# A change to a kernel

A Trainium2 kernel in raw Bass. Each change is traced through the code before it is run; then its result is given, and at the end why.

## The inputs

From the reference program:

~~~python
kernel_name = 'mk_cond_resid_d4_seqx_r4_8ca259'
~~~

The reference program's inputs, by name, type and shape:

~~~text
x: float32 [64, 64, 512]
itok_B_0_3: int32 [64]
itok_B_0_6: int32 [64]
itok_B_0_7: int32 [64]
itok_B_1_198: int32 [64]
L0_cond_W_base: float32 [512, 512]
L0_cond_Wt: float32 [512, 512]
L0_cond_A: float32 [4, 16, 512]
L0_cond_B_w: float32 [4, 512, 16]
L0_cond_Wp: float32 [512, 512]
L0_cond_scaling: float32 [4]
L1_cond_W: float32 [512, 512]
L1_cond_A: float32 [8, 16, 512]
L1_cond_Bm: float32 [8, 512, 16]
L1_cond_scalings: float32 [8]
L2_cond_weights: float32 [8, 64, 64]
L3_cond_weights: float32 [200, 64, 64]
~~~

## The kernel

This version passes the check below. Parts that the changes do not touch are left out, as marked.

~~~python
from contextlib import ExitStack
import concourse.bass as bass
from concourse import mybir
ALU = mybir.AluOpType
ACT = mybir.ActivationFunctionType
F32 = mybir.dt.float32
F32R = mybir.dt.float32r
I32 = mybir.dt.int32
PART = 128
BATCH = 64
SEQ = 64
D = 512
RANK = 16
E0 = 4
E1 = 8
E2 = 8
E3 = 200
KC = D // PART
PAIRS = BATCH * SEQ // PART
QUAD = 4
QUADS = PAIRS // QUAD
R0 = E0 * RANK
R1 = E1 * RANK
T0_ROWS = E1 * R0
ZR = 4 * RANK
def p_slot(i):
    return QUAD * (i & 1)
def wait(eng, sem, value):
    if not isinstance(value, int) or value > 0:
        eng.wait_ge(sem, value)
# ... lines 31 to 38 stand in the diff
        ident = sb("ident", [PART, PART])
        ident2 = sb("ident2", [PART, SEQ])
        owner = sb("owner", [PART, E1])
        ids = sb("ids", [PART, 4, BATCH], I32)
        code_part = sb("code_part", [1, 3, BATCH], I32)
        ef_code = sb("ef_code", [1, PAIRS], I32)
        g_code = sb("g_code", [1, QUADS], I32)
# ... lines 46 to 55 stand in the diff
        b1_sb = sb("b1_sb", [PART, E1, KC, RANK])
# ... lines 57 to 93 stand in the diff
        p_ps = ctx.enter_context(nc.psum_tensor("p_ps", [PART, D], F32))
        bank = [y_ps[0][:, 0:D], y_ps[0][:, D:], y_ps[1][:, 0:D], y_ps[1][:, D:],
                o_ps[0][:, :], o_ps[1][:, :], z_ps[:, :], p_ps[:, :]]
# ... lines 97 to 109 stand in the diff
        setup_act = sem("setup_act")
        setup_dve = sem("setup_dve")
        table_out = sem("table_out")
        iota_set, code_step, code_set, rows_set = sem("iota_set"), sem("code_step"), sem("code_set"), sem("rows_set")
        w2_placed = sem("w2_placed")
        p_done, ph_set, pl_set = sem("p_done"), sem("ph_set"), sem("pl_set")
        x_in = [sem(f"x_in{h}") for h in range(2)]
        xh_set, xl_set = sem("xh_set"), sem("xl_set")
        y_done, yh_set, yl_set = sem("y_done"), sem("yh_set"), sem("yl_set")
        rest_set = sem("rest_set")
        u_placed = sem("u_placed")
        z_done, zh_set, zl_set = sem("z_done"), sem("zh_set"), sem("zl_set")
        v_in = [sem(f"v_in{u}") for u in range(QUAD)]
        o_done, o_set = sem("o_done"), sem("o_set")
        o_out = [sem(f"o_out{h}") for h in range(2)]
# ... lines 125 to 151 stand in the diff
                             x_rows[:, bass.ds(QUAD * i + 2 * h, 2), :]).then_inc(x_in[h], 16)
            def store(i, h):
                sp.wait_ge(o_set, QUAD * i + 2 * h + 2)
                sp.dma_start(out_rows[:, bass.ds(QUAD * i + 2 * h, 2), :],
                             o_sb[:, 2 * h:2 * h + 2, :]).then_inc(o_out[h], 16)
            for h in range(2):
                load(0, h)
            sp.wait_ge(code_set, 1)
            def fetch_v(i, u):
                wait(sp, o_done, QUAD * (i - 1) + u + 1)
                code = sp.value_load(ef_code[0:1, bass.ds(QUAD * i + u, 1)], min_val=0, max_val=(E0 * E1) ** 2 - 1)
                for b in range(2):
                    ef = (code >> (5 * b)) & (E0 * E1 - 1)
                    f = (code >> (5 * b + 2)) & (E1 - 1)
                    for part, row in ((0, ef * RANK), (1, f * RANK + T0_ROWS)):
                        to = 32 * b + 16 * part
                        sp.dma_start(v_sel[u][to:to + RANK, :, :].rearrange("p h d -> p (h d)").bitcast(F32),
                                     v_table[bass.ds(row, RANK), :]).then_inc(v_in[u], 16)
            sp.wait_ge(setup_dve, DVE_DONE["v1_low"])
            sp.dma_start(v_table[T0_ROWS:, :],
                         v1_parts[:, :, :].rearrange("p h d -> p (h d)").bitcast(F32)).then_inc(table_out, 16)
            for n in range(E1 // 2):
                sp.wait_ge(setup_dve, DVE_DONE[f"t0_{n}_low"])
# ... lines 175 to 181 stand in the diff
                for h in range(2):
                    if not last:
                        load(i + 1, h)
# ... lines 185 to 189 left out
            with sp.Fori(1, QUADS - 1) as i:
                turn(i)
            turn(QUADS - 1, last=True)
            for h in range(2):
                sp.wait_ge(o_out[h], 16 * QUADS)
        @block.gpsimd
        def _(pool):
            nc.gpsimd.iota(lane[:, :], pattern=[[0, PAIRS]], base=0, channel_multiplier=1).then_inc(iota_set, 1)
            nc.gpsimd.memset(ident[:, :], 0.0).then_inc(ones_set, 1)
            nc.gpsimd.memset(owner[:, :], 1.0).then_inc(ones_set, 1)
            pool.wait_ge(ones_set, 2)
            nc.gpsimd.affine_select(out=ident[:, :], in_=ident[:, :], compare_op=ALU.not_equal, fill=1.0,
                                    base=0, pattern=[[-1, PART]], channel_multiplier=1).then_inc(ident_set, 1)
            nc.gpsimd.affine_select(out=owner[:, :], in_=owner[:, :], compare_op=ALU.is_ge, fill=0.0,
                                    base=0, pattern=[[-RANK, E1]], channel_multiplier=1).then_inc(ones_set, 1)
            pool.wait_ge(ones_set, 3)
            nc.gpsimd.affine_select(out=owner[:, :], in_=owner[:, :], compare_op=ALU.is_ge, fill=0.0,
                                    base=RANK - 1, pattern=[[RANK, E1]], channel_multiplier=-1).then_inc(ident_set, 1)
            for t in w2_diag:
# ... lines 209 to 222 stand in the diff
                    for part, e in ((0, (code >> (5 * b)) & (E0 - 1)), (1, ((code >> (5 * b + 2)) & (E1 - 1)) + E0)):
                        col = 32 * b + 16 * part
                        nc.gpsimd.tensor_copy(
# ... lines 226 to 231 stand in the diff
                place_u(0, u)
            def turn(i, last=False):
                for u in range(QUAD):
                    if not (last and u >= 2):
                        pool.wait_ge(z_done, QUAD * i + u + 1)
                        place_u(i + (u + 2) // QUAD, (u + 2) % QUAD)
            turn(0)
            with pool.Fori(1, QUADS - 1) as i:
                turn(i)
# ... lines 241 to 252 stand in the diff
            def read(name, dst, src):
# ... lines 254 to 277 stand in the diff
                wait(act, y_done, QUAD * i + u - 1)
                nc.scalar.activation(xh[u % 2][:, :], x_raw[:, u, :], ACT.Copy).then_inc(xh_set, 1)
            def high_y(i, u):
# ... lines 281 to 283 left out
                nc.scalar.activation(yh[u % 2][:, :, :],
                                     y_ps[u % 2][:, :].rearrange("p (k h t) -> p h k t", k=KC, h=2)[:, 0],
                                     ACT.Copy).then_inc(yh_set, 1)
            def high_p(i):
                act.wait_ge(p_done, i + 1)
                wait(act, y_done, QUAD * (i - 1))
                for b in range(2):
                    rows = slice(SEQ * b, SEQ * b + SEQ)
                    nc.scalar.activation(p_mix[rows, bass.ds(p_slot(i), QUAD), 0, rows],
                                         p_ps[rows, 0:QUAD * SEQ].rearrange("p (n d) -> p n d", d=SEQ),
                                         ACT.Copy).then_inc(ph_set, 1)
            def copy_out(i, u):
                act.wait_ge(o_done, QUAD * i + u + 1)
                wait(act, o_out[u // 2], 16 * i)
                nc.scalar.activation(o_sb[:, u, :], o_ps[u % 2][:, :], ACT.Copy).then_inc(o_set, 1)
            def step(i, u, last):
# ... lines 300 to 304 left out
                for b in range(2):
                    rows, toks = slice(ZR // 2 * b, ZR // 2 * b + ZR // 2), slice(SEQ * b, SEQ * b + SEQ)
                    nc.scalar.activation(zh[u % 2][rows, toks], z_ps[rows, toks], ACT.Copy).then_inc(zh_set, 1)
                if not (last and u >= QUAD - 2):
                    split_x(i, u + 2)
# ... lines 310 to 319 stand in the diff
            with act.Fori(1, QUADS - 1) as i:
                for u in range(QUAD):
                    step(i, u, False)
# ... lines 323 to 325 left out
        def _(dve):
            def link(ins):
                steps[0] += 1
# ... lines 329 to 334 stand in the diff
                half = slice(SEQ * b, SEQ * b + SEQ)
                link(nc.vector.tensor_scalar(lane64[half, :], lane[half, :], float(-SEQ * b), None, ALU.add))
                last = nc.vector.scalar_tensor_tensor(
                    out=w3_rows[half, :], in0=ids[half, 3, :].rearrange("p (j b) -> p b j", b=2)[:, b],
                    scalar=float(SEQ), in1=lane64[half, :], op0=ALU.mult, op1=ALU.add)
# ... lines 340 to 342 left out
            link(nc.vector.scalar_tensor_tensor(out=code_part[:, 0, :], in0=ids[0:1, 1, :], scalar=float(E0),
                                                in1=ids[0:1, 0, :], op0=ALU.mult, op1=ALU.add))
            ef = code_part[:, 0, :].rearrange("p (j b) -> p b j", b=2)
            link(nc.vector.scalar_tensor_tensor(out=ef_code[:, :], in0=ef[:, 1], scalar=float(E0 * E1),
                                                in1=ef[:, 0], op0=ALU.mult, op1=ALU.add))
            src, n, step_of = ids[0:1, 2, :], BATCH // 2, float(E2)
            for to in (code_part[:, 1, 0:BATCH // 2], code_part[:, 2, 0:BATCH // 4], g_code[:, :]):
                two = src.rearrange("p (j b) -> p b j", b=2)
                last = nc.vector.scalar_tensor_tensor(out=to, in0=two[:, 1], scalar=step_of, in1=two[:, 0],
                                                      op0=ALU.mult, op1=ALU.add)
                src, step_of = to, step_of * step_of
                if to.shape[1] > QUADS:
# ... lines 355 to 418 stand in the diff
                wait(dve, y_done, QUAD * i + u - 1)
                nc.vector.tensor_tensor(xl[u % 2][:, :], x_raw[:, u, :], xh[u % 2][:, :].bitcast(F32),
                                        ALU.subtract).then_inc(xl_set, 1)
            def low_y(i, u):
# ... lines 423 to 426 left out
                rest = y_rest[u % 2][:, :].rearrange("p (k t) -> p k t", k=KC)
                nc.vector.tensor_tensor(rest, y[:, 0], yh[u % 2][:, :, :].bitcast(F32),
                                        ALU.subtract).then_inc(rest_set, 1)
                dve.wait_ge(rest_set, QUAD * i + u + 1)
                nc.vector.tensor_tensor(yl[u % 2][:, :, :], y[:, 1], rest, ALU.add).then_inc(yl_set, 1)
            def low_p(i):
                dve.wait_ge(ph_set, 2 * (i + 1))
                wait(dve, y_done, QUAD * (i - 1))
                for b in range(2):
                    rows = slice(SEQ * b, SEQ * b + SEQ)
                    now = p_mix[rows, bass.ds(p_slot(i), QUAD), :, rows].rearrange("p n h d -> p h n d")
                    nc.vector.tensor_tensor(now[:, 1],
                                            p_ps[rows, 0:QUAD * SEQ].rearrange("p (n d) -> p n d", d=SEQ),
# ... lines 440 to 446 stand in the diff
            def place_w2(i):
                wait(dve, p_done, i)
                code = dve.value_load(g_code[0:1, bass.ds(i, 1)], min_val=0, max_val=E2 ** (2 * QUAD) - 1)
                for u in range(QUAD):
                    for b in range(2):
                        g = (code >> (3 * (2 * u + b))) & (E2 - 1)
                        rows = slice(SEQ * b, SEQ * b + SEQ)
                        nc.vector.tensor_copy(w2_diag[u][rows, rows],
                                              w2T[rows, bass.ds(g, 1), :].rearrange("p a c -> p (a c)")
                                              ).then_inc(w2_placed, 1)
            def step(i, u, last):
# ... lines 458 to 464 left out
                for b in range(2):
                    rows, toks = slice(ZR // 2 * b, ZR // 2 * b + ZR // 2), slice(SEQ * b, SEQ * b + SEQ)
                    nc.vector.tensor_tensor(zl[u % 2][rows, toks], z_ps[rows, toks],
                                            zh[u % 2][rows, toks].bitcast(F32), ALU.subtract).then_inc(zl_set, 1)
                if not (last and u >= QUAD - 2):
                    split_x(i, u + 2)
                if u == 1 and not last:
# ... lines 472 to 482 stand in the diff
            with dve.Fori(1, QUADS - 1) as i:
                for u in range(QUAD):
                    step(i, u, False)
            for u in range(QUAD):
                step(QUADS - 1, u, True)
# ... lines 488 to 504 stand in the diff
                                               w1_sb[:, o, PART * k:PART * k + PART], ident[:, :])
                last.then_inc(setup_ps, 1)
            pe.wait_ge(wp_in, 16)
            for s in range(KC):
                for o in range(KC):
                    last = nc.tensor.transpose(bank_of(f"wpT_{s}")[:, PART * o:PART * o + PART],
                                               wp_sb[:, o, s::KC], ident[:, :])
                last.then_inc(setup_ps, 1)
            pe.wait_ge(a1_in, 16)
            free_bank("a1T")
            for k in range(KC):
# ... lines 516 to 584 stand in the diff
                wait(pe, pl_set, 2 * i)
                for u in range(QUAD):
                    last = mm(p_ps[:, SEQ * u:SEQ * u + SEQ], w2_diag[u][:, :],
                              w3_all[:, bass.ds(QUAD * i + u, 1), :].rearrange("p a d -> p (a d)"), True, True)
                last.then_inc(p_done, 1)
            def mix(i, u):
                i, u = i + u // QUAD, u % QUAD
                pe.wait_ge(xl_set, QUAD * i + u + 1)
                wait(pe, yl_set, QUAD * i + u - 1)
                if u == 0:
                    pe.wait_ge(pl_set, 2 * (i + 1))
                both = p_mix[:, bass.ds(p_slot(i) + u, 1), :, :].rearrange("p a h d -> p (a h d)")
                for k in range(KC):
                    at = 2 * PART * k
                    cols = slice(PART * k, PART * k + PART)
                    mm(y_ps[u % 2][:, at:at + 2 * PART], xh[u % 2][:, cols], both, True, False)
                    last = mm(y_ps[u % 2][:, at:at + PART], xl[u % 2][:, cols],
                              p_mix[:, bass.ds(p_slot(i) + u, 1), 0, :].rearrange("p a d -> p (a d)"), False, True)
                last.then_inc(y_done, 1)
            def step(i, u, last):
                if u == 1 and not last:
                    token_mix(i + 1)
                if not (last and u == QUAD - 1):
                    mix(i, u + 1)
# ... lines 609 to 612 left out
                z = z_ps[0:ZR, 0:PART]
                for k in range(KC):
                    mm(z, u_sel[n][:, 0, k, :], yh[n][:, k, :], k == 0, False)
                    mm(z, u_sel[n][:, 0, k, :], yl[n][:, k, :], False, False)
                    done = mm(z, u_sel[n][:, 1, k, :], yh[n][:, k, :], False, k == KC - 1)
# ... lines 618 to 634 stand in the diff
                for u in range(QUAD):
                    step(i, u, False)
# ... lines 637 to 656 left out
~~~

## The check

Each version is built for the chip and then run in the instruction-level simulator with its race detector on. The run must end, and the outputs must be finite and agree with the reference within bounds. A version can fail by a data race, a semaphore race, a deadlock, NaN or inf, wrong values, a read of memory that it has not written, or a refusal by the build. The simulator fills memory that was never written with NaN and refuses most reads of bytes that still belong to an earlier tile.

## Change 1, to the kernel above

~~~diff
--- before.py
+++ after.py
@@ -31,8 +31,8 @@
 def build(nc, x, e0_ids, e1_ids, e2_ids, e3_ids, w_base, w_t, a0, b0, w_p, s0, w1, a1, b1, s1, w2, w3, out):
     ctx = ExitStack()
     with ctx:
-        def sb(name, shape, dt=F32):
-            return ctx.enter_context(nc.sbuf_tensor(name, shape, dt))
+        def sb(name, shape, dt=F32, of=ctx):
+            return of.enter_context(nc.sbuf_tensor(name, shape, dt))
         def sem(name):
             return ctx.enter_context(nc.semaphore(name))
         v_table = nc.dram_tensor("v_table", [T0_ROWS + R1, 2 * D], F32, kind="Internal").ap()
@@ -46,10 +46,33 @@
         lane = sb("lane", [PART, PAIRS], I32)
         lane64 = sb("lane64", [PART, PAIRS], I32)
         w3_rows = sb("w3_rows", [PART, PAIRS], I32)
-        wb_sb = sb("wb_sb", [PART, KC, D])
-        wt_sb = sb("wt_sb", [PART, KC, D])
-        wp_sb = sb("wp_sb", [PART, KC, D])
-        w1_sb = sb("w1_sb", [PART, KC, D])
+        first = ExitStack()
+        w1_sb = sb("w1_sb", [PART, KC, D], of=first)
+        wp_sb = sb("wp_sb", [PART, KC, D], of=first)
+        first.close()
+        t0_parts = sb("t0_parts", [PART, E1 // 2, 2, D], F32R, of=first)
+        first.close()
+        o_sb = sb("o_sb", [PART, QUAD, D])
+        yh = [sb(f"yh{n}", [PART, KC, PART], F32R) for n in range(2)]
+        yl = [sb(f"yl{n}", [PART, KC, PART], F32R) for n in range(2)]
+        second = ExitStack()
+        wb_sb = sb("wb_sb", [PART, KC, D], of=second)
+        wt_sb = sb("wt_sb", [PART, KC, D], of=second)
+        second.close()
+        xh = [sb(f"xh{n}", [PART, D], F32R) for n in range(2)]
+        xl = [sb(f"xl{n}", [PART, D], F32R) for n in range(2)]
+        y_rest = [sb(f"y_rest{n}", [PART, D]) for n in range(2)]
+        u_sel = [sb(f"u_sel{n}", [PART, 2, KC, ZR], F32R) for n in range(2)]
+        third = ExitStack()
+        wpT = sb("wpT", [PART, 2, KC, D], F32R, of=third)
+        third.close()
+        g01 = sb("g01", [PART, 2, KC, D], F32R)
+        fourth = ExitStack()
+        wt = sb("wt", [PART, 2, KC, D], F32R, of=fourth)
+        fourth.close()
+        v_sel = [sb(f"v_sel{u}", [PART, 2, D], F32R) for u in range(QUAD)]
+        wb = sb("wb", [PART, 2, KC, D], F32R)
+        g1 = sb("g1", [PART, 2, KC, D], F32R)
         a0_sb = sb("a0_sb", [R0, D])
         a1_sb = sb("a1_sb", [PART, D])
         b0_sb = sb("b0_sb", [PART, E0, KC, RANK])
@@ -57,37 +80,29 @@
         s0_sb = sb("s0_sb", [PART, E0])
         s1_sb = sb("s1_sb", [PART, E1])
         w2_sb = sb("w2_sb", [PART, E2 // 2, SEQ])
-        b0_by = sb("b0_by", [PART, KC, E0, RANK])
+        b0_by = sb("b0_by", [PART, 2, KC, E0, RANK], F32R)
+        b0_now = sb("b0_now", [PART, KC, E0, RANK])
         b1_by = sb("b1_by", [PART, KC, E1, RANK])
-        g1 = sb("g1", [PART, KC, D])
-        wpT = sb("wpT", [PART, KC, D])
-        a0T = sb("a0T", [PART, KC, R0])
-        a1T = sb("a1T", [PART, KC, R1])
-        v0T = sb("v0T", [PART, KC, 2, R0])
+        a0T = sb("a0T", [PART, 2, KC, R0], F32R)
+        a1T = sb("a1T", [PART, 2, KC, R1], F32R)
+        v0 = sb("v0", [R0, D])
+        v0T = sb("v0T", [PART, 2, KC, 2, R0], F32R)
+        u0T = sb("u0T", [R0, D])
+        gu1T = sb("gu1T", [PART, D])
         v1 = sb("v1", [PART, D])
         v1_parts = sb("v1_parts", [PART, 2, D], F32R)
-        cross = sb("cross", [PART, E1, R0])
+        cross_all = sb("cross_all", [PART, E1, R0])
+        cross = sb("cross", [PART, 2, E1, R0], F32R)
         v0g1 = sb("v0g1", [PART, D])
         t0_sum = sb("t0_sum", [PART, 2, D])
-        t0_parts = sb("t0_parts", [PART, E1 // 2, 2, D], F32R)
-        gh = sb("gh", [PART, KC, D], F32R)
-        gl = sb("gl", [PART, KC, D], F32R)
         u_tab = sb("u_tab", [PART, 2, KC, E0 + E1, RANK], F32R)
         w2T = sb("w2T", [PART, E2, SEQ])
         w3_all = sb("w3_all", [PART, PAIRS, SEQ])
         p_mix = sb("p_mix", [PART, 2 * QUAD, 2, PART], F32R)
         w2_diag = [sb(f"w2_diag{u}", [PART, PART]) for u in range(QUAD)]
         x_raw = sb("x_raw", [PART, QUAD, D])
-        xh = [sb(f"xh{n}", [PART, D], F32R) for n in range(2)]
-        xl = [sb(f"xl{n}", [PART, D], F32R) for n in range(2)]
-        yh = [sb(f"yh{n}", [PART, KC, PART], F32R) for n in range(2)]
-        yl = [sb(f"yl{n}", [PART, KC, PART], F32R) for n in range(2)]
-        y_rest = [sb(f"y_rest{n}", [PART, D]) for n in range(2)]
-        u_sel = [sb(f"u_sel{n}", [PART, 2, KC, ZR], F32R) for n in range(2)]
         zh = [sb(f"zh{n}", [PART, PART], F32R) for n in range(2)]
         zl = [sb(f"zl{n}", [PART, PART], F32R) for n in range(2)]
-        v_sel = [sb(f"v_sel{u}", [PART, 2, D], F32R) for u in range(QUAD)]
-        o_sb = sb("o_sb", [PART, QUAD, D])
         y_ps = [ctx.enter_context(nc.psum_tensor(f"y_ps{n}", [PART, 2 * D], F32)) for n in range(2)]
         o_ps = [ctx.enter_context(nc.psum_tensor(f"o_ps{n}", [PART, D], F32)) for n in range(2)]
         z_ps = ctx.enter_context(nc.psum_tensor("z_ps", [PART, D], F32))
@@ -97,13 +112,13 @@
         ones_set = sem("ones_set")
         ident_set = sem("ident_set")
         ident2_set = sem("ident2_set")
-        zero_set = sem("zero_set")
+        zero_set, v_zero = sem("zero_set"), sem("v_zero")
         ids_in = sem("ids_in")
         a1_in, w1_in, wb_in = sem("a1_in"), sem("w1_in"), sem("wb_in")
         a0_in, wt_in, wp_in = sem("a0_in"), sem("wt_in"), sem("wp_in")
         b0_in, b1_in, w2_in = sem("b0_in"), sem("b1_in"), sem("w2_in")
-        w3_in = sem("w3_in")
-        wb_plus = sem("wb_plus")
+        w3_in = [sem(f"w3_in{n}") for n in range(2)]
+        w1_plus, wb_plus = sem("w1_plus"), sem("wb_plus")
         b_scaled = sem("b_scaled")
         w3_plus = sem("w3_plus")
         setup_ps = sem("setup_ps")
@@ -125,27 +140,30 @@
         x_rows = x.rearrange("(n b) s d -> n (b s) d", b=2).rearrange("n p d -> p n d")
         out_rows = out.rearrange("(n b) s d -> n (b s) d", b=2).rearrange("n p d -> p n d")
         w3_flat = w3.rearrange("e c d -> (e c) d")
-        ORDER = ["g1_0", "g1_1", "g1_2", "g1_3", "wpT_0", "wpT_1", "wpT_2", "wpT_3",
-                 "a1T", "v1", "v0T", "cross", "v0g1", "t0_0", "t0_1", "t0_2", "t0_3",
-                 "w2T", "a0T", "u0", "gu1", "g01_0", "g01_1", "g01_2", "g01_3"]
-        ACT_STEPS = ["g1_0", "g1_1", "g1_2", "g1_3", "wpT_0", "wpT_1", "wpT_2", "wpT_3",
-                     "a1T", "v1", "v1_high", "v0g1", "t0_0_high", "t0_1_high", "t0_2_high", "t0_3_high",
-                     "u0", "gu1", "g01_0", "g01_1", "g01_2", "g01_3"]
-        DVE_STEPS = ["g1_0", "g1_1", "g1_2", "g1_3", "v1_low", "v0T", "cross",
+        ORDER = {"g1_0": 0, "g1_1": 1, "g1_2": 2, "g1_3": 3, "wpT_0": 4, "wpT_1": 5, "wpT_2": 6, "wpT_3": 7,
+                 "a1T": 0, "a0T": 1, "w2T": 2, "v1": 3, "v0": 4, "gu1T": 5, "v0T": 6, "u0T": 7,
+                 "v0g1": 0, "cross": 1, "gu1": 2, "u0": 3, "t0_0": 4, "t0_1": 5, "t0_2": 6, "t0_3": 7,
+                 "g01_0": 4, "g01_1": 5, "g01_2": 6, "g01_3": 2}
+        ACT_STEPS = ["g1_0", "g1_1", "g1_2", "g1_3", "wb_high", "wpT_0", "wpT_1", "wpT_2", "wpT_3",
+                     "a1T", "a0T", "b0_high", "v1", "v1_high", "wt_high", "v0", "gu1T", "v0T", "u0T",
+                     "v0g1", "cross_high", "gu1", "u0", "t0_0_high", "t0_1_high", "t0_2_high", "t0_3_high",
+                     "g01_0", "g01_1", "g01_2", "g01_3"]
+        DVE_STEPS = ["g1_0", "g1_1", "g1_2", "g1_3", "wb_low", "wpT_0", "wpT_1", "wpT_2", "wpT_3",
+                     "a1T", "a0T", "b0_low", "w2T_0", "w2T", "v1_low", "wt_low", "v0T", "cross", "cross_low", "gu1", "u0",
                      "t0_0", "t0_1", "t0_0_low", "t0_2", "t0_1_low", "t0_3", "t0_2_low", "t0_3_low",
-                     "w2T_0", "w2T", "a0T", "u0", "gu1", "g01_0", "g01_1", "g01_2", "g01_3"]
+                     "g01_0", "g01_1", "g01_2", "g01_3"]
         ACT_DONE = {name: n + 1 for n, name in enumerate(ACT_STEPS)}
         DVE_DONE = {name: n + 1 for n, name in enumerate(DVE_STEPS)}
         place = {name: n for n, name in enumerate(ORDER)}
         def bank_of(name):
-            return bank[place[name] % 8]
+            return bank[ORDER[name]]
         block = ctx.enter_context(nc.Block())
         @block.sync
         def _(sp):
             sp.dma_start(w1_sb[:, :, :], w1.rearrange("(c p) d -> p c d", p=PART)).then_inc(w1_in, 16)
             sp.dma_start(wp_sb[:, :, :], w_p.rearrange("(c p) d -> p c d", p=PART)).then_inc(wp_in, 16)
+            sp.dma_start(wb_sb[:, :, :], w_base.rearrange("(c p) d -> p c d", p=PART)).then_inc(wb_in, 16)
             sp.dma_start(wt_sb[:, :, :], w_t.rearrange("(c p) d -> p c d", p=PART)).then_inc(wt_in, 16)
-            sp.dma_start(wb_sb[:, :, :], w_base.rearrange("(c p) d -> p c d", p=PART)).then_inc(wb_in, 16)
             def load(i, h):
                 wait(sp, xl_set, QUAD * (i - 1) + 2 * h + 2)
                 sp.dma_start(x_raw[:, 2 * h:2 * h + 2, :],
@@ -175,7 +193,7 @@
                 sp.dma_start(v_table[PART * n:PART * n + PART, :],
                              t0_parts[:, n, :, :].rearrange("p h d -> p (h d)").bitcast(F32)).then_inc(table_out, 16)
             sp.wait_ge(table_out, 16 * (1 + E1 // 2))
-            sp.wait_ge(zero_set, 13)
+            sp.wait_ge(v_zero, QUAD)
             for u in range(QUAD):
                 fetch_v(0, u)
             def turn(i, last=False):
@@ -209,14 +227,12 @@
                 nc.gpsimd.memset(t[:, :], 0.0).then_inc(zero_set, 1)
             for t in zh + zl:
                 nc.gpsimd.memset(t[:, :].bitcast(F32), 0.0).then_inc(zero_set, 1)
-            for t in v_sel:
-                nc.gpsimd.memset(t[:, :, :].bitcast(F32), 0.0).then_inc(zero_set, 1)
             nc.gpsimd.memset(p_mix[:, :, :, :].bitcast(F32), 0.0).then_inc(zero_set, 1)
             pool.wait_ge(rows_set, 1)
             for j in range(PAIRS):
                 pool.indirect_dma_start(
                     out=w3_all[:, j, :], out_offset=None, in_=w3_flat,
-                    in_offset=bass.IndirectOffsetOnAxis(ap=w3_rows[:, j:j + 1], axis=0)).then_inc(w3_in, 16)
+                    in_offset=bass.IndirectOffsetOnAxis(ap=w3_rows[:, j:j + 1], axis=0)).then_inc(w3_in[min(j // QUAD, 1)], 16)
             def place_u(i, u):
                 code = pool.value_load(ef_code[0:1, bass.ds(QUAD * i + u, 1)], min_val=0, max_val=(E0 * E1) ** 2 - 1)
                 for b in range(2):
@@ -226,6 +242,9 @@
                             u_sel[u % 2][:, :, :, col:col + RANK],
                             u_tab[:, :, :, bass.ds(e, 1), :].rearrange("p h k a r -> p h k (a r)")
                         ).then_inc(u_placed, 1)
+            pool.wait_ge(setup_ps, place["u0T"] + 1)
+            for t in v_sel:
+                nc.gpsimd.memset(t[:, :, :].bitcast(F32), 0.0).then_inc(v_zero, 1)
             pool.wait_ge(code_set, 1)
             pool.wait_ge(setup_dve, DVE_DONE["gu1"])
             for u in range(2):
@@ -241,12 +260,12 @@
             turn(QUADS - 1, last=True)
         @block.scalar
         def _(act):
-            for n, t in enumerate((e0_ids, e1_ids, e2_ids, e3_ids)):
-                act.dma_start(ids[:, n, :], t.partition_broadcast(PART)).then_inc(ids_in, 16)
             act.dma_start(b0_sb[:, :, :, :], b0.rearrange("e (p s) r -> p e s r", s=KC)).then_inc(b0_in, 16)
             act.dma_start(s0_sb[:, :], s0.partition_broadcast(PART)).then_inc(b0_in, 16)
             act.dma_start(b1_sb[:, :, :, :], b1.rearrange("e (p s) r -> p e s r", s=KC)).then_inc(b1_in, 16)
             act.dma_start(s1_sb[:, :], s1.partition_broadcast(PART)).then_inc(b1_in, 16)
+            for n, t in enumerate((e0_ids, e1_ids, e2_ids, e3_ids)):
+                act.dma_start(ids[:, n, :], t.partition_broadcast(PART)).then_inc(ids_in, 16)
             act.dma_start(a1_sb[:, :], a1.rearrange("f r d -> (f r) d")).then_inc(a1_in, 16)
             act.dma_start(a0_sb[:, :], a0.rearrange("e r d -> (e r) d")).then_inc(a0_in, 16)
             act.dma_start(w2_sb[:, :, :], w2.rearrange("(n g) c d -> (g c) n d", g=2)).then_inc(w2_in, 16)
@@ -254,24 +273,36 @@
                 act.wait_ge(setup_ps, place[name] + 1)
                 nc.scalar.activation(dst, src, ACT.Copy).then_inc(setup_act, 1)
             for k in range(KC):
-                read(f"g1_{k}", g1[:, k, :], bank_of(f"g1_{k}"))
-            for k in range(KC):
-                read(f"wpT_{k}", wpT[:, k, :], bank_of(f"wpT_{k}"))
-            read("a1T", a1T[:, :, :].rearrange("p k r -> p (k r)"), bank_of("a1T"))
+                read(f"g1_{k}", g1[:, 0, k, :], bank_of(f"g1_{k}"))
+            act.wait_ge(wb_plus, KC)
+            nc.scalar.activation(wb[:, 0, :, :], wb_sb[:, :, :], ACT.Copy).then_inc(setup_act, 1)
+            for k in range(KC):
+                read(f"wpT_{k}", wpT[:, 0, k, :], bank_of(f"wpT_{k}"))
+            read("a1T", a1T[:, 0, :, :].rearrange("p k r -> p (k r)"), bank_of("a1T"))
+            read("a0T", a0T[:, 0, :, :].rearrange("p k r -> p (k r)"), bank_of("a0T")[:, 0:KC * R0])
+            act.wait_ge(b_scaled, 1)
+            nc.scalar.activation(b0_by[:, 0, :, :, :], b0_now[:, :, :, :], ACT.Copy).then_inc(setup_act, 1)
             read("v1", v1[:, :].rearrange("p (n s) -> p s n", s=KC),
                  bank_of("v1").rearrange("p (s n) -> p s n", s=KC))
             act.wait_ge(setup_act, ACT_DONE["v1"])
             nc.scalar.activation(v1_parts[:, 0, :], v1[:, :], ACT.Copy).then_inc(setup_act, 1)
+            act.wait_ge(wt_in, 16)
+            nc.scalar.activation(wt[:, 0, :, :], wt_sb[:, :, :], ACT.Copy).then_inc(setup_act, 1)
+            read("v0", v0[:, :], bank_of("v0")[0:R0, :])
+            read("gu1T", gu1T[:, :], bank_of("gu1T"))
+            read("v0T", v0T[:, 0, :, :, :], bank_of("v0T")[:, 0:KC * R0].rearrange("p (k r) -> p k r", k=KC)
+                 .unsqueeze(2).to_broadcast([PART, KC, 2, R0]))
+            read("u0T", u0T[:, :], bank_of("u0T")[0:R0, :])
             read("v0g1", v0g1[:, :], bank_of("v0g1"))
+            act.wait_ge(setup_dve, DVE_DONE["cross"])
+            nc.scalar.activation(cross[:, 0, :, :], cross_all[:, :, :], ACT.Copy).then_inc(setup_act, 1)
+            read("gu1", u_tab[:, 0, :, E0:, :].rearrange("p k e r -> p k (e r)"),
+                 bank_of("gu1").rearrange("p (k r) -> p k r", k=KC))
+            read("u0", u_tab[:, 0, :, 0:E0, :].rearrange("p k e r -> p k (e r)"),
+                 bank_of("u0")[:, 0:KC * R0].rearrange("p (k r) -> p k r", k=KC))
             for n in range(E1 // 2):
                 act.wait_ge(setup_dve, DVE_DONE[f"t0_{n}"])
                 nc.scalar.activation(t0_parts[:, n, 0, :], t0_sum[:, n % 2, :], ACT.Copy).then_inc(setup_act, 1)
-            read("u0", u_tab[:, 0, :, 0:E0, :].rearrange("p k e r -> p k (e r)"),
-                 bank_of("u0")[:, 0:KC * R0].rearrange("p (k r) -> p k r", k=KC))
-            read("gu1", u_tab[:, 0, :, E0:, :].rearrange("p k e r -> p k (e r)"),
-                 bank_of("gu1").rearrange("p (k r) -> p k r", k=KC))
-            for k in range(KC):
-                read(f"g01_{k}", gh[:, k, :], bank_of(f"g01_{k}"))
             def split_x(i, u):
                 i, u = i + u // QUAD, u % QUAD
                 act.wait_ge(x_in[u // 2], 16 * (i + 1))
@@ -310,10 +341,14 @@
                 if u == 1 and not last:
                     high_p(i + 1)
                 copy_out(i, u)
-            act.wait_ge(zero_set, 13)
+            act.wait_ge(zero_set, 9)
+            act.wait_ge(setup_dve, DVE_DONE["wt_low"])
             high_p(0)
             split_x(0, 0)
             split_x(0, 1)
+            for k in range(KC):
+                read(f"g01_{k}", g01[:, 0, k, :], bank_of(f"g01_{k}"))
+            act.wait_ge(table_out, 16 * (1 + E1 // 2))
             high_y(0, 0)
             for u in range(QUAD):
                 step(0, u, False)
@@ -329,6 +364,11 @@
                 ins.then_inc(code_step, 1)
                 dve.wait_ge(code_step, steps[0])
             steps = [0]
+            dve.wait_ge(ident_set, 1)
+            dve.wait_ge(w1_in, 16)
+            for k in range(KC):
+                blk = w1_sb[:, k, PART * k:PART * k + PART]
+                nc.vector.tensor_tensor(blk, blk, ident[:, :], ALU.add).then_inc(w1_plus, 1)
             dve.wait_ge(ids_in, 64)
             dve.wait_ge(iota_set, 1)
             for b in range(2):
@@ -355,64 +395,63 @@
                     link(last)
             last.then_inc(code_set, 1)
             dve.wait_ge(ident_set, 2)
-            for b in range(2):
-                half = slice(SEQ * b, SEQ * b + SEQ)
-                nc.vector.tensor_copy(ident2[half, :], ident[half, half]).then_inc(ident2_set, 1)
-            def read(name, dst, src, in1, op):
-                dve.wait_ge(setup_ps, place[name] + 1)
-                nc.vector.tensor_tensor(dst, src, in1, op).then_inc(setup_dve, 1)
-            for k in range(KC):
-                dve.wait_ge(setup_act, ACT_DONE[f"g1_{k}"])
-                blk = slice(PART * k, PART * k + PART)
-                read(f"g1_{k}", g1[:, k, blk], bank_of(f"g1_{k}")[:, blk], ident[:, :], ALU.add)
-            for (b_in, b_sb, b_by, s_sb, n) in ((b0_in, b0_sb, b0_by, s0_sb, E0), (b1_in, b1_sb, b1_by, s1_sb, E1)):
+            for (b_in, b_sb, b_by, s_sb, n) in ((b0_in, b0_sb, b0_now, s0_sb, E0), (b1_in, b1_sb, b1_by, s1_sb, E1)):
                 dve.wait_ge(b_in, 32)
                 nc.vector.tensor_tensor(b_by[:, :, :, :].rearrange("p s e r -> p e s r"), b_sb[:, :, :, :],
                                         s_sb[:, :].unsqueeze(2).unsqueeze(3).to_broadcast([PART, n, KC, RANK]),
                                         ALU.mult).then_inc(b_scaled, 1)
-            dve.wait_ge(setup_act, ACT_DONE["v1_high"])
-            nc.vector.tensor_tensor(v1_parts[:, 1, :], v1[:, :], v1_parts[:, 0, :].bitcast(F32),
-                                    ALU.subtract).then_inc(setup_dve, 1)
-            dve.wait_ge(setup_ps, place["v0T"] + 1)
-            nc.vector.tensor_copy(v0T[:, :, :, :],
-                                  bank_of("v0T")[:, 0:KC * R0].rearrange("p (k r) -> p k r", k=KC).unsqueeze(2)
-                                  .to_broadcast([PART, KC, 2, R0])).then_inc(setup_dve, 1)
-            read("cross", cross[:, :, :], bank_of("cross")[:, 0:R0].unsqueeze(1).to_broadcast([PART, E1, R0]),
-                 owner[:, :].unsqueeze(2).to_broadcast([PART, E1, R0]), ALU.mult)
+            def read(name, dst, src, in1, op):
+                dve.wait_ge(setup_ps, place[name] + 1)
+                nc.vector.tensor_tensor(dst, src, in1, op).then_inc(setup_dve, 1)
+            def low(dst, src, high, ready):
+                dve.wait_ge(setup_act, ACT_DONE[ready])
+                nc.vector.tensor_tensor(dst, src, high.bitcast(F32), ALU.subtract).then_inc(setup_dve, 1)
+            def read_low(name, dst, src, high):
+                dve.wait_ge(setup_act, ACT_DONE[name])
+                read(name, dst, src, high.bitcast(F32), ALU.subtract)
+            for b in range(2):
+                half = slice(SEQ * b, SEQ * b + SEQ)
+                nc.vector.tensor_copy(ident2[half, :], ident[half, half]).then_inc(ident2_set, 1)
+            for k in range(KC):
+                read_low(f"g1_{k}", g1[:, 1, k, :], bank_of(f"g1_{k}"), g1[:, 0, k, :])
             dve.wait_ge(wb_in, 16)
             for k in range(KC):
                 blk = wb_sb[:, k, PART * k:PART * k + PART]
                 nc.vector.tensor_tensor(blk, blk, ident[:, :], ALU.add).then_inc(wb_plus, 1)
+            low(wb[:, 1, :, :], wb_sb[:, :, :], wb[:, 0, :, :], "wb_high")
+            for k in range(KC):
+                read_low(f"wpT_{k}", wpT[:, 1, k, :], bank_of(f"wpT_{k}"), wpT[:, 0, k, :])
+            read_low("a1T", a1T[:, 1, :, :].rearrange("p k r -> p (k r)"), bank_of("a1T"),
+                     a1T[:, 0, :, :].rearrange("p k r -> p (k r)"))
+            read_low("a0T", a0T[:, 1, :, :].rearrange("p k r -> p (k r)"), bank_of("a0T")[:, 0:KC * R0],
+                     a0T[:, 0, :, :].rearrange("p k r -> p (k r)"))
+            low(b0_by[:, 1, :, :, :], b0_now[:, :, :, :], b0_by[:, 0, :, :, :], "b0_high")
+            w2_bank = bank_of("w2T")[0:SEQ, :].rearrange("p (g c) -> p g c", c=SEQ)
+            eye = ident[0:SEQ, 0:SEQ].unsqueeze(1).to_broadcast([SEQ, E2, SEQ])
+            for b in range(2):
+                read("w2T", w2T[SEQ * b:SEQ * b + SEQ, :, :], w2_bank, eye, ALU.add)
+            low(v1_parts[:, 1, :], v1[:, :], v1_parts[:, 0, :], "v1_high")
+            low(wt[:, 1, :, :], wt_sb[:, :, :], wt[:, 0, :, :], "wt_high")
+            read_low("v0T", v0T[:, 1, :, :, :], bank_of("v0T")[:, 0:KC * R0].rearrange("p (k r) -> p k r", k=KC)
+                     .unsqueeze(2).to_broadcast([PART, KC, 2, R0]), v0T[:, 0, :, :, :])
+            read("cross", cross_all[:, :, :], bank_of("cross")[:, 0:R0].unsqueeze(1).to_broadcast([PART, E1, R0]),
+                 owner[:, :].unsqueeze(2).to_broadcast([PART, E1, R0]), ALU.mult)
+            low(cross[:, 1, :, :], cross_all[:, :, :], cross[:, 0, :, :], "cross_high")
+            read_low("gu1", u_tab[:, 1, :, E0:, :].rearrange("p k e r -> p k (e r)"),
+                     bank_of("gu1").rearrange("p (k r) -> p k r", k=KC),
+                     u_tab[:, 0, :, E0:, :].rearrange("p k e r -> p k (e r)"))
+            read_low("u0", u_tab[:, 1, :, 0:E0, :].rearrange("p k e r -> p k (e r)"),
+                     bank_of("u0")[:, 0:KC * R0].rearrange("p (k r) -> p k r", k=KC),
+                     u_tab[:, 0, :, 0:E0, :].rearrange("p k e r -> p k (e r)"))
             dve.wait_ge(setup_act, ACT_DONE["v0g1"])
-            def t0_low(n):
-                dve.wait_ge(setup_act, ACT_DONE[f"t0_{n}_high"])
-                nc.vector.tensor_tensor(t0_parts[:, n, 1, :], t0_sum[:, n % 2, :],
-                                        t0_parts[:, n, 0, :].bitcast(F32), ALU.subtract).then_inc(setup_dve, 1)
             for n in range(E1 // 2):
                 if n >= 2:
                     dve.wait_ge(setup_dve, DVE_DONE[f"t0_{n - 2}_low"])
                 read(f"t0_{n}", t0_sum[:, n % 2, :], bank_of(f"t0_{n}"), v0g1[:, :], ALU.add)
                 if n > 0:
-                    t0_low(n - 1)
-            t0_low(E1 // 2 - 1)
-            w2_bank = bank_of("w2T")[0:SEQ, :].rearrange("p (g c) -> p g c", c=SEQ)
-            eye = ident[0:SEQ, 0:SEQ].unsqueeze(1).to_broadcast([SEQ, E2, SEQ])
-            for b in range(2):
-                read("w2T", w2T[SEQ * b:SEQ * b + SEQ, :, :], w2_bank, eye, ALU.add)
-            dve.wait_ge(setup_ps, place["a0T"] + 1)
-            nc.vector.tensor_copy(a0T[:, :, :].rearrange("p k r -> p (k r)"),
-                                  bank_of("a0T")[:, 0:KC * R0]).then_inc(setup_dve, 1)
-            dve.wait_ge(setup_act, ACT_DONE["u0"])
-            read("u0", u_tab[:, 1, :, 0:E0, :].rearrange("p k e r -> p k (e r)"),
-                 bank_of("u0")[:, 0:KC * R0].rearrange("p (k r) -> p k r", k=KC),
-                 u_tab[:, 0, :, 0:E0, :].rearrange("p k e r -> p k (e r)").bitcast(F32), ALU.subtract)
-            dve.wait_ge(setup_act, ACT_DONE["gu1"])
-            read("gu1", u_tab[:, 1, :, E0:, :].rearrange("p k e r -> p k (e r)"),
-                 bank_of("gu1").rearrange("p (k r) -> p k r", k=KC),
-                 u_tab[:, 0, :, E0:, :].rearrange("p k e r -> p k (e r)").bitcast(F32), ALU.subtract)
-            for k in range(KC):
-                dve.wait_ge(setup_act, ACT_DONE[f"g01_{k}"])
-                read(f"g01_{k}", gl[:, k, :], bank_of(f"g01_{k}"), gh[:, k, :].bitcast(F32), ALU.subtract)
+                    low(t0_parts[:, n - 1, 1, :], t0_sum[:, (n - 1) % 2, :], t0_parts[:, n - 1, 0, :],
+                        f"t0_{n - 1}_high")
+            low(t0_parts[:, n, 1, :], t0_sum[:, n % 2, :], t0_parts[:, n, 0, :], f"t0_{n}_high")
             def split_x(i, u):
                 i, u = i + u // QUAD, u % QUAD
                 dve.wait_ge(xh_set, QUAD * i + u + 1)
@@ -440,7 +479,9 @@
                                             now[:, 0].bitcast(F32), ALU.subtract).then_inc(pl_set, 1)
             def add_w3(i):
                 if isinstance(i, int) and i == 0:
-                    dve.wait_ge(w3_in, 16 * PAIRS)
+                    dve.wait_ge(w3_in[0], 16 * QUAD)
+                else:
+                    dve.wait_ge(w3_in[1], 16 * (PAIRS - QUAD))
                 w = w3_all[:, bass.ds(QUAD * i, QUAD), :]
                 nc.vector.tensor_tensor(w, w, ident2[:, :].unsqueeze(1).to_broadcast([PART, QUAD, SEQ]),
                                         ALU.add).then_inc(w3_plus, 1)
@@ -472,11 +513,13 @@
                     low_p(i + 1)
             dve.wait_ge(ident2_set, 2)
             add_w3(0)
-            dve.wait_ge(zero_set, 13)
+            dve.wait_ge(zero_set, 9)
             place_w2(0)
             low_p(0)
             split_x(0, 0)
             split_x(0, 1)
+            for k in range(KC):
+                read_low(f"g01_{k}", g01[:, 1, k, :], bank_of(f"g01_{k}"), g01[:, 0, k, :])
             low_y(0, 0)
             for u in range(QUAD):
                 step(0, u, False)
@@ -488,17 +531,22 @@
         @block.tensor
         def _(pe):
             def free_bank(name):
-                n = place[name] - 8
-                if n >= 0:
-                    before = ORDER[n]
-                    if before in ACT_DONE:
-                        pe.wait_ge(setup_act, ACT_DONE[before])
-                    if before in DVE_DONE:
-                        pe.wait_ge(setup_dve, DVE_DONE[before])
+                for before in list(ORDER)[:place[name]]:
+                    if ORDER[before] == ORDER[name]:
+                        last = before
+                if last in ACT_DONE:
+                    pe.wait_ge(setup_act, ACT_DONE[last])
+                if last in DVE_DONE:
+                    pe.wait_ge(setup_dve, DVE_DONE[last])
             def mm(dst, lhsT, rhs, start, stop):
                 return nc.tensor.matmul(dst, lhsT, rhs, start=start, stop=stop)
+            def product(dst, lhsT, rhs, chunks=KC):
+                for k in range(chunks):
+                    for a, b in ((0, 0), (0, 1), (1, 0)):
+                        last = mm(dst, lhsT(a, k), rhs(b, k), k == 0 and a == b == 0, k == chunks - 1 and a == 1)
+                return last
             pe.wait_ge(ident_set, 1)
-            pe.wait_ge(w1_in, 16)
+            pe.wait_ge(w1_plus, KC)
             for k in range(KC):
                 for o in range(KC):
                     last = nc.tensor.transpose(bank_of(f"g1_{k}")[:, PART * o:PART * o + PART],
@@ -516,69 +564,65 @@
                 last = nc.tensor.transpose(bank_of("a1T")[:, PART * k:PART * k + PART],
                                            a1_sb[:, PART * k:PART * k + PART], ident[:, :])
             last.then_inc(setup_ps, 1)
+            pe.wait_ge(a0_in, 16)
+            free_bank("a0T")
+            for k in range(KC):
+                last = nc.tensor.transpose(bank_of("a0T")[:, R0 * k:R0 * k + R0],
+                                           a0_sb[:, PART * k:PART * k + PART], ident[0:R0, 0:R0])
+            last.then_inc(setup_ps, 1)
+            pe.wait_ge(w2_in, 16)
+            free_bank("w2T")
+            for n in range(E2 // 2):
+                last = nc.tensor.transpose(bank_of("w2T")[0:SEQ, PART * n:PART * n + PART],
+                                           w2_sb[:, n, :], ident[:, :])
+            last.then_inc(setup_ps, 1)
             free_bank("v1")
             pe.wait_ge(b_scaled, 2)
             for s in range(KC):
                 last = nc.tensor.transpose(bank_of("v1")[:, PART * s:PART * s + PART],
                                            b1_by[:, s, :, :].rearrange("p e r -> p (e r)"), ident[:, :])
             last.then_inc(setup_ps, 1)
+            free_bank("v0")
+            pe.wait_ge(setup_dve, DVE_DONE["b0_low"])
+            product(bank_of("v0")[0:R0, :], lambda a, s: b0_by[:, a, s, :, :].rearrange("p e r -> p (e r)"),
+                    lambda b, s: wpT[:, b, s, :]).then_inc(setup_ps, 1)
+            free_bank("gu1T")
+            pe.wait_ge(setup_dve, DVE_DONE["a1T"])
+            product(bank_of("gu1T"), lambda a, k: a1T[:, a, k, :], lambda b, k: wb[:, b, k, :]).then_inc(setup_ps, 1)
             free_bank("v0T")
-            pe.wait_ge(setup_act, ACT_DONE["wpT_3"])
-            for t in range(KC):
-                for s in range(KC):
-                    last = mm(bank_of("v0T")[:, R0 * t:R0 * t + R0], wpT[:, s, PART * t:PART * t + PART],
-                              b0_by[:, s, :, :].rearrange("p e r -> p (e r)"), s == 0, s == KC - 1)
+            pe.wait_ge(setup_act, ACT_DONE["v0"])
+            for k in range(KC):
+                last = nc.tensor.transpose(bank_of("v0T")[:, R0 * k:R0 * k + R0],
+                                           v0[:, PART * k:PART * k + PART], ident[0:R0, 0:R0])
             last.then_inc(setup_ps, 1)
+            free_bank("u0T")
+            pe.wait_ge(setup_dve, DVE_DONE["wt_low"])
+            product(bank_of("u0T")[0:R0, :], lambda a, k: a0T[:, a, k, :],
+                    lambda b, k: wt[:, b, k, :]).then_inc(setup_ps, 1)
+            free_bank("v0g1")
             pe.wait_ge(setup_dve, DVE_DONE["v0T"])
-            pe.wait_ge(setup_act, ACT_DONE["a1T"])
+            product(bank_of("v0g1"), lambda a, k: v0T[:, a, k, :, :].rearrange("p t r -> p (t r)"),
+                    lambda b, k: g1[:, b, k, :]).then_inc(setup_ps, 1)
             free_bank("cross")
-            for k in range(KC):
-                last = mm(bank_of("cross")[:, 0:R0], a1T[:, k, :], v0T[:, k, 0, :], k == 0, k == KC - 1)
+            product(bank_of("cross")[:, 0:R0], lambda a, k: a1T[:, a, k, :],
+                    lambda b, k: v0T[:, b, k, 0, :]).then_inc(setup_ps, 1)
+            free_bank("gu1")
+            pe.wait_ge(setup_act, ACT_DONE["gu1T"])
+            for k in range(KC):
+                last = nc.tensor.transpose(bank_of("gu1")[:, PART * k:PART * k + PART],
+                                           gu1T[:, PART * k:PART * k + PART], ident[:, :])
             last.then_inc(setup_ps, 1)
-            free_bank("v0g1")
-            for k in range(KC):
-                last = mm(bank_of("v0g1")[:, :], v0T[:, k, :, :].rearrange("p t r -> p (t r)"), g1[:, k, :],
-                          k == 0, k == KC - 1)
+            free_bank("u0")
+            pe.wait_ge(setup_act, ACT_DONE["u0T"])
+            for k in range(KC):
+                last = nc.tensor.transpose(bank_of("u0")[:, R0 * k:R0 * k + R0],
+                                           u0T[:, PART * k:PART * k + PART], ident[0:R0, 0:R0])
             last.then_inc(setup_ps, 1)
-            pe.wait_ge(setup_dve, DVE_DONE["cross"])
-            pe.wait_ge(setup_act, ACT_DONE["v1"])
+            pe.wait_ge(setup_dve, DVE_DONE["cross_low"])
             for n in range(E1 // 2):
                 free_bank(f"t0_{n}")
-                mm(bank_of(f"t0_{n}")[:, :], cross[:, 2 * n:2 * n + 2, :].rearrange("p f r -> p (f r)"), v1[:, :],
-                   True, True).then_inc(setup_ps, 1)
-            pe.wait_ge(w2_in, 16)
-            free_bank("w2T")
-            for n in range(E2 // 2):
-                last = nc.tensor.transpose(bank_of("w2T")[0:SEQ, PART * n:PART * n + PART],
-                                           w2_sb[:, n, :], ident[:, :])
-            last.then_inc(setup_ps, 1)
-            pe.wait_ge(a0_in, 16)
-            free_bank("a0T")
-            for k in range(KC):
-                last = nc.tensor.transpose(bank_of("a0T")[:, R0 * k:R0 * k + R0],
-                                           a0_sb[:, PART * k:PART * k + PART], ident[0:R0, 0:R0])
-            last.then_inc(setup_ps, 1)
-            pe.wait_ge(wt_in, 16)
-            pe.wait_ge(setup_dve, DVE_DONE["a0T"])
-            free_bank("u0")
-            for t in range(KC):
-                for k in range(KC):
-                    last = mm(bank_of("u0")[:, R0 * t:R0 * t + R0], wt_sb[:, k, PART * t:PART * t + PART],
-                              a0T[:, k, :], k == 0, k == KC - 1)
-            last.then_inc(setup_ps, 1)
-            pe.wait_ge(wb_plus, KC)
-            free_bank("gu1")
-            for t in range(KC):
-                for k in range(KC):
-                    last = mm(bank_of("gu1")[:, PART * t:PART * t + PART], wb_sb[:, k, PART * t:PART * t + PART],
-                              a1T[:, k, :], k == 0, k == KC - 1)
-            last.then_inc(setup_ps, 1)
-            for t in range(KC):
-                free_bank(f"g01_{t}")
-                for k in range(KC):
-                    last = mm(bank_of(f"g01_{t}")[:, :], wb_sb[:, k, PART * t:PART * t + PART], g1[:, k, :],
-                              k == 0, k == KC - 1)
-                last.then_inc(setup_ps, 1)
+                product(bank_of(f"t0_{n}"), lambda a, k: cross[:, a, 2 * n:2 * n + 2, :].rearrange("p f r -> p (f r)"),
+                        lambda b, k: v1_parts[:, b, :], chunks=1).then_inc(setup_ps, 1)
             def token_mix(i):
                 pe.wait_ge(w2_placed, 2 * QUAD * (i + 1))
                 pe.wait_ge(w3_plus, i + 1)
@@ -618,17 +662,22 @@
                 done.then_inc(z_done, 1)
                 wait(pe, o_set, QUAD * i + u - 1)
                 for k in range(KC):
-                    mm(o_ps[n][:, :], yh[n][:, k, :], gh[:, k, :], k == 0, False)
-                    mm(o_ps[n][:, :], yh[n][:, k, :], gl[:, k, :], False, False)
-                    mm(o_ps[n][:, :], yl[n][:, k, :], gh[:, k, :], False, False)
+                    mm(o_ps[n][:, :], yh[n][:, k, :], g01[:, 0, k, :], k == 0, False)
+                    mm(o_ps[n][:, :], yh[n][:, k, :], g01[:, 1, k, :], False, False)
+                    mm(o_ps[n][:, :], yl[n][:, k, :], g01[:, 0, k, :], False, False)
                 pe.wait_ge(zl_set, 2 * (QUAD * i + u + 1))
                 pe.wait_ge(v_in[u], 64 * (i + 1))
                 mm(o_ps[n][:, :], zh[n][:, :], v_sel[u][:, 0, :], False, False)
                 mm(o_ps[n][:, :], zh[n][:, :], v_sel[u][:, 1, :], False, False)
                 mm(o_ps[n][:, :], zl[n][:, :], v_sel[u][:, 0, :], False, True).then_inc(o_done, 1)
+            pe.wait_ge(setup_dve, DVE_DONE["t0_3"])
+            token_mix(0)
+            for t in range(KC):
+                free_bank(f"g01_{t}")
+                product(bank_of(f"g01_{t}"), lambda a, k: wb[:, a, k, PART * t:PART * t + PART],
+                        lambda b, k: g1[:, b, k, :]).then_inc(setup_ps, 1)
+            mix(0, 0)
             pe.wait_ge(setup_dve, DVE_DONE["g01_3"])
-            token_mix(0)
-            mix(0, 0)
             for u in range(QUAD):
                 step(0, u, False)
             with pe.Fori(1, QUADS - 1) as i:
~~~

### Trace

1. The diff, hunk by hunk.
   - `sb` takes a stack. Four closed stacks overlay buffers: `w1_sb`+`wp_sb`, then `t0_parts`, then `o_sb`/`yh`/`yl`; `wb_sb`+`wt_sb` under `xh`/`xl`/`y_rest`/`u_sel`; `wpT` under `g01`; `wt` under `v_sel`.
   - Setup tensors become high/low F32R pairs. New buffers are `wb`, `wt`, `g01`, `b0_now`, `v0`, `u0T`, `gu1T` and `cross_all`.
   - New semaphores are `v_zero`, `w1_plus` and `w3_in[0..1]`.
   - `ORDER` becomes a dict from name to bank; both step lists are reordered.
   - SP: the order of `wb`/`wt` loads changes, and there is a `v_zero` wait.
   - Pool: the `v_sel` memsets move behind `setup_ps`, and `w3_in` is split.
   - ACT: DMA order, reads, `zero_set` 9 and a `table_out` wait.
   - DVE: `w1_plus`, the `low`/`read_low` helpers, order, and the `w3_in` waits.
   - PE: `free_bank`, `product`, a new sequence, and `g01` after `token_mix(0)`.

2. Space. The four overlay regions take 16384 bytes each per partition, `wb` and `g1` 16384 each, which is 96 KiB. The remaining buffers come to roughly 85 to 90 KiB. The Trainium skill (SBUF page) gives about 208 KiB usable, so it fits by a wide margin.

3. Are steps and indices in line? PE increments `setup_ps` in the order g1 (0-3), wpT (4-7), a1T 8, a0T 9, w2T 10, v1 11, v0 12, gu1T 13, v0T 14, u0T 15, v0g1 16, cross 17, gu1 18, u0 19, t0 20-23, g01 24-27. The dict has that order. ACT's code matches `ACT_STEPS`, through v1, v1_high, wt_high, v0, gu1T. DVE's code matches `DVE_STEPS`: two w2T reads are `w2T_0` and `w2T`, and the t0 loop issues t0_0, t0_1, t0_0_low, t0_2, t0_1_low, t0_3, t0_2_low, t0_3_low. The names agree with their counts.

4. Banks. `free_bank` takes the latest earlier user: a1T waits on g1_0, gu1 (bank 2) on w2T, u0 (3) on v1, t0_0 (4) on v0, g01_3 (2) on gu1. `token_mix(0)` writes bank 7 after `DVE_DONE["t0_3"]`. `mix(0, 0)` writes banks 0 and 1, whose last users v0g1 and cross were read before t0_3 finished (DVE waits for ACT's v0g1). Banks 2, 4, 5 and 6 are reused after `DVE_DONE["g01_3"]`. Closed.

5. First overlay. ACT writes `t0_parts` after DVE's t0_n, which waits on PE steps later than every transpose of `w1_sb` and `wp_sb`. ACT writes `yh`, then `o_sb`, after `act.wait_ge(table_out, 80)`, so all five stores have finished. DVE's `yl` write needs `rest`, whose write has `yh` as an operand; the wait for `yh` is in left-out lines, though the store order depends on it.

6. Second overlay. `xh` lies over `wb_sb`, and ACT waits for `DVE_DONE["wt_low"]`, past wb_low. `y_rest` and `u_sel` lie over `wt_sb`, read by wt_high and wt_low; Pool's wait for DVE gu1 is later than wt_low, which itself waited for wt_high. Closed.

7. Third and fourth. `g01` is written after PE's g01 products, later than v0, the only PE reader of `wpT`. `v_sel` is cleared after `pool.wait_ge(setup_ps, 16)`, meaning that u0T has read `wt`. SP waits `v_zero` 4 before `fetch_v(0, u)`. `zero_set` now counts 4+4+1 = 9, which is what both waits ask.

8. Does the `w3_in` split hold? Trips j=0..3 give 64 on the first semaphore, and 28 DMAs give 448 on the second; DVE waits for the full 64 and 448. No partial count is used.

9. Is there a cycle? PE issues g01 before `mix(0, 0)`, while ACT splits x first. `split_x` needs `x_in`, loaded early by SP. `high_p(0)` needs `p_done`, which needs DVE's `place_w2(0)`, placed after the t0 lows. ACT's table_out wait rests on SP, which needs only finished lows. No cycle.

10. Same-engine reads on DVE. `low(wb...)` reads `wb_sb` after waiting for wb_high, which waited `wb_plus` 4. The cross low waits for cross_high, which waited for cross. Both round trips close the read-after-write.

11. Who writes `u_tab` before Pool's first read? `place_u(0, u)` copies `u_tab[:, :, :, bass.ds(e, 1), :]` for two parts. Part 0 has `e = (code >> (5 * b)) & (E0 - 1)`, so e is 0 to 3. Part 1 has e from 4 to 11. Entries 0..3 are written by the u0 step: ACT writes half 0 with `read("u0", u_tab[:, 0, :, 0:E0, :]...)`, and DVE half 1 with `read_low("u0", u_tab[:, 1, :, 0:E0, :]...)`. Entries 4..11 come from gu1.

12. Which wait covers them? Pool has `pool.wait_ge(code_set, 1)` and the unchanged `pool.wait_ge(setup_dve, DVE_DONE["gu1"])`. In the old list DVE ran `"u0", "gu1"`, so gu1's count included u0. The new list reads `"cross", "cross_low", "gu1", "u0"`. By count: g1 1-4, wb_low 5, wpT 6-9, a1T 10, a0T 11, b0_low 12, w2T 13-14, v1_low 15, wt_low 16, v0T 17, cross 18, cross_low 19, gu1 20, u0 21. Pool goes on at 20; DVE's u0 write brings 21.

13. Could another wait order u0 anyway? `setup_ps` 16 is u0T, earlier than u0 at 20 on PE. DVE's gu1 waited for `ACT_DONE["gu1"]` and for `setup_ps` 19, and ACT issues u0 after gu1. `place_u` holds only the `value_load`. The 32 indirect DMAs delay Pool in time, but Pool waits on nothing that follows u0. So both ACT's and DVE's writes to `u_tab` entries 0..3 are unordered with Pool's copies for u = 0 and 1. Later `place_u` calls follow `z_done`; PE had waited for t0_3 (past 21), so those are ordered.

14. Weighing. The overlays, banks, counts and queues hold as far as the printed lines show. The missing order in step 13 exists on every schedule, since e of part 0 always lands in 0..3. Whether unwritten bytes are actually read depends on timing; Pool's long DMA issue makes correct values likely, so a never-written read or NaN is less likely than the detector's report. The forecast is a data race on `u_tab` between Pool's `tensor_copy` and the u0 writes.

Verdict before the run: it fails with a data race (chance of passing: 5 in 100).

### Result

The version failed with a data race.

~~~text
RaceCondition: Single-core race (core 0)
READ(u_tab) without proper synchronization with prior op WRITE(u_tab) which is Activation instruction #34, but this READ is only synchronized with Activation instructions through #33.
Prior Instruction I-1712 : ACT Activation wait:S[setup_ps]>=20 out=[dt.float32r@u_tab_set:[[1536, 128], [192, 4], [1, 64]]] in=[dt.float32@y_ps1_set+512:[[1024, 128], [1, 256]], 0, 1, 0] func=ActivationFunctionType.Copy  update:S[setup_act]++1
Current Instruction I-954 :  PL TensorCopy out=[dt.float32r@u_sel0_set:[[512, 128], [64, 8], [1, 16]]] in=[dt.float32r@u_tab_set:R[Pool_tmp_961][[1536, 128], [192, 8], [1, 16]]]  update:S[u_placed]++1
~~~

## Trying a fix

Step 13, with the counts of step 12, found this fault: the message pairs ACT #34, the `u0` copy that waits for `setup_ps` 20, with Pool's `u_tab` read, synchronized only through #33. Pool's wait must name the later DVE step, `u0`, count 21.

~~~diff
--- before.py
+++ after.py
@@ -247,5 +247,5 @@
                 nc.gpsimd.memset(t[:, :, :].bitcast(F32), 0.0).then_inc(v_zero, 1)
             pool.wait_ge(code_set, 1)
-            pool.wait_ge(setup_dve, DVE_DONE["gu1"])
+            pool.wait_ge(setup_dve, DVE_DONE["u0"])
             for u in range(2):
                 place_u(0, u)
~~~

DVE's `u0` step follows its `gu1` step and waits for `ACT_DONE["u0"]`, so count 21 covers all four writes to `u_tab`. Nothing leading to that count needs Pool's `place_u`, and the `v_sel` memsets stay before the wait, so no cycle is added. Space and counts do not change. The remaining risk is a second fault hidden behind this one in the overlays or the left-out lines; the printed waits show none. Chance of passing: 90 in 100.

The patched version passed the check.

The run confirms the cure in the simulator; the patched version was not run on a chip. The longer wait orders Pool's copies after ACT's and DVE's `u0` writes and adds no more order than those reads need. The overlays, the bank reuse and the `w3_in` split passed together, and no run tested one of them alone.

## Why change 1 failed

The code gives the rule: Pool's copy must be ordered after both writers of the `u_tab` entries it reads. Before the change, DVE ran `"u0", "gu1"`, so the same wait also covered `u0`.

A chip is exposed as well: the Trainium skill's overview says that engines synchronize only through semaphores, and that unsynced access to the same memory is a real hazard. Whether stale bytes would be read is timing, not run.

The trace in hindsight. The forecast was right, and steps 11 to 13 decided it. The message confirms the ACT half of the pair; the DVE half named in step 13 has the same gap by the code but is not in the message. Step 5 rested partly on left-out lines for `yl`. The patched version's pass bears out, for the simulator, what the trace found of the overlays, the bank reuse, the `w3_in` split and the absence of a cycle. Step 14's remark that Pool's long DMA issue makes correct values likely was a guess about timing, not run.

To carry over. When a change reorders steps counted by one semaphore, recheck each unchanged wait on a named step: list every step whose writes the waiter reads or whose buffers it overwrites, and confirm that each is still ordered at or before the named step, through that engine's own waits where another engine does it, or is ordered by another wait of the waiter.
